# A change to a kernel

A Trainium2 kernel in raw Bass. Each change is traced through the code before it is run; then its result is given, and at the end why.

## The kernel

This version passes the check below. Parts that the changes do not touch are left out, as marked.

~~~python
import itertools
from contextlib import ExitStack
import concourse.bass as bass
from concourse import mybir
F32 = mybir.dt.float32
F32R = mybir.dt.float32r
BF16 = mybir.dt.bfloat16
I32 = mybir.dt.int32
U32 = mybir.dt.uint32
ALU = mybir.AluOpType
ACT = mybir.ActivationFunctionType
AX = mybir.AxisListType
# ... lines 13 to 27 left out
        self.up = (sem, by)
# ... lines 29 to 40 left out
def build_program(nc, A):
# ... lines 42 to 44 left out
    TB = L // P
    KD = D // P
# ... lines 47 to 54 left out
    GT = 4
    G = T // GT
    GW = GT * P
# ... lines 58 to 61 left out
    with ExitStack() as ctx:
# ... lines 63 to 73 left out
        psum = ctx.enter_context(nc.psum_tensor("psum", [P, 8, 512], F32))
# ... lines 75 to 88 left out
        sc = Chain(ctx.enter_context(nc.semaphore("scalar_own")))
# ... lines 90 to 97 left out
        def normalise(e, t, out):
            return e.tensor_scalar(out, x[:, t, :], mv[:, t, 0:1], rstd[:, t:t + 1], ALU.subtract, ALU.mult)
# ... lines 100 to 106 left out
        class Quantise:
# ... lines 108 to 136 left out
            def gpsimd(self, e):
                e.tensor_tensor(self.r, self.r, self.c, ALU.subtract).then_inc(*pl.up())
# ... lines 139 to 162 left out
        class QuantiseMax(Quantise):
# ... lines 164 to 166 left out
            def vector(self, e, step):
# ... lines 168 to 178 left out
                if step == 5:
                    e.wait_ge(*self.at)
                    e.scalar_tensor_tensor(out=self.r, in0=self.c, scalar=LEAST, in1=self.r, op0=ALU.max,
                                           op1=ALU.subtract).then_inc(*self.summed.up)
# ... lines 183 to 210 left out
        def ffn0(tag):
            with ExitStack() as scope:
# ... lines 213 to 334 left out
                with nc.Block() as block:
# ... lines 336 to 491 left out
                    def _(e):
                        def evacuate(p, i):
# ... lines 494 to 497 left out
                            e.activation(XT[p % 2][0][:, :, 2 * i * P:2 * (i + 1) * P],
                                         psum[:, 3, :].rearrange("p (k n) -> p k n", k=KD),
                                         ACT.Copy).then_inc(*xhi.up)
# ... lines 501 to 521 left out
                        def split_high(item, dst):
                            e.wait_ge(*raw_there(item))
                            e.activation(dst, raw(item)[:], ACT.Copy).then_inc(*split_hi.up)
# ... lines 525 to 546 left out
                        e.activation(b1[:].rearrange("p e c -> p (e c)"), psum[:, 0, 0:NE * C0], ACT.Copy).then_inc(
# ... lines 548 to 584 left out
                    def _(e):
# ... lines 586 to 592 left out
                        def gates(t):
                            if tag == "a":
                                e.wait_ge(*stat_in(t + 1))
                            small(e.scalar_tensor_tensor(out=junk, in0=x[:, t, :], scalar=mv[:, t, 0:1], in1=gdiff,
                                                         op0=ALU.subtract, op1=ALU.mult, accum_out=gate[:, t:t + 1]))
# ... lines 598 to 604 left out
                        def batch(k):
                            last = RUNS[k - 1][-1][0] + RUNS[k - 1][-1][1] if k else 0
                            for t0, n in RUNS[k]:
# ... lines 608 to 613 left out
                                e.tensor_tensor(ahead[:, run], sums[:, run], first[:, run], ALU.subtract).then_inc(*dv.up())
# ... lines 615 to 639 left out
                        def low_x(p, i):
# ... lines 641 to 643 left out
                            e.tensor_tensor(lo[:, :, cols], psum[:, 3, :].rearrange("p (k n) -> p k n", k=KD),
                                            hi[:, :, cols].bitcast(F32), ALU.subtract).then_inc(*xlo.up)
                        def split_low(item, dst, nth):
                            hi, lo = dst
                            e.wait_ge(*split_hi(nth))
                            e.tensor_tensor(lo, raw(item)[:], hi.bitcast(F32), ALU.subtract).then_inc(*split_vec.up)
                        def low(n):
                            hi, lo = HS[n % 3]
                            e.wait_ge(*hid_ok(n + 1))
                            e.tensor_tensor(lo[:], HB[n % 2][:], hi[:].bitcast(F32),
                                            ALU.subtract).then_inc(*low_ok.up)
# ... lines 655 to 702 left out
                        e.tensor_tensor(gdiff, RAW[0][:, D:2 * D], RAW[0][:, 0:D], ALU.subtract).then_inc(*gdiff_ok.up)
# ... lines 704 to 721 left out
                        e.tensor_tensor(b1rs[1][:], b1r[:], b1rs[0][:].bitcast(F32), ALU.subtract).then_inc(*lo_rows.up)
# ... lines 723 to 767 left out
                    def _(e):
                        def split(p):
# ... lines 770 to 774 left out
                            e.tensor_tensor(lo, raw(item)[:], hi.bitcast(F32),
                                            ALU.subtract).then_inc(*split_pool.up)
                        def split_low(k):
                            hi, lo = piece_dst(*AB[k])
                            e.wait_ge(*split_hi(4 + k + 1))
                            e.tensor_tensor(lo, raw(10 + k)[:], hi.bitcast(F32),
                                            ALU.subtract).then_inc(*split_pool.up)
# ... lines 782 to 897 left out
        def attn0():
            with ExitStack() as scope:
# ... lines 900 to 907 left out
                V, QT = ring(scope, "av", [P, NH * V1 + VW - V1], 4), ring(scope, "aqT", [P, 2 * KD, P], 3)
                QE, AT = ring(scope, "aqe", [P, KD, 2, P], 2), ring(scope, "aat", [P, NH, P], 2)
                ST, DN = ring(scope, "ast", [P, KD, HPP, VW], 2), ring(scope, "adn", [P, 2, NH], 2)
# ... lines 911 to 919 left out
                pat, po = (psum[:, 4, :], psum[:, 5, :]), psum[:, 6, :]
                quads = (pat[0], pat[1], po, pqk)
# ... lines 922 to 926 left out
                xn_ok, xhi, proj, min_ok, exp_ok = (event(n) for n in ("xn", "xhi", "a0_proj", "a0_min", "a0_exp"))
                v_ok, qk_ok, qkturn, qt_ok, qe_ok = (event(f"a0_{n}") for n in ("v", "qk", "qkturn", "qt", "qe"))
                sc_ok, st_ok, kv_ok, po_ok = (event(f"a0_{n}") for n in ("sc", "st", "kv", "po"))
# ... lines 930 to 968 left out
                with nc.Block() as block:
# ... lines 970 to 985 left out
                    def _(e):
# ... lines 987 to 992 left out
                        def spare(key):
                            if misc_use[key]:
                                e.wait_ge(*misc_free(misc_use[key]))
# ... lines 996 to 1044 left out
                        def heads_product(t):
                            qt, st, at, v = QT[t % 3], ST[t % 2], AT[t % 2], V[t % 4]
                            e.wait_ge(*st_ok(t + 1))
                            e.wait_ge(*at_vec(2 * t + 2))
                            for q in range(NH // 4):
                                k, h0 = q * 4 // HPP, q * 4 % HPP
                                e.matmul(po[:, q * P:(q + 1) * P],
                                         st[:, k, h0:h0 + 4, :].rearrange("p h e -> p (h e)"), qt[:, k, :],
# ... lines 1053 to 1055 left out
                            for h in range(NH):
                                r0 = h % 4 * VW
                                m = e.matmul(po[r0:r0 + VW, h // 4 * P:(h // 4 + 1) * P], v[:, h * V1:h * V1 + VW],
# ... lines 1059 to 1061 left out
                        def running_sum(t):
                            for k in range(KD):
                                m = e.matmul(kv[:, k, :], QK[t % 4][:, D + k * P:D + (k + 1) * P],
                                             V[t % 4][:, k * HPP * V1:(k + 1) * HPP * V1],
                                             start=(t % TB == 0 and k == 0), stop=(t % TB == TB - 1),
# ... lines 1067 to 1142 left out
                    def _(e):
                        def turned(key):
                            e.wait_ge(*misc_in(misc_use[key] + 1))
                        def weights(n, second):
# ... lines 1147 to 1152 left out
                            if kind == "plain":
                                turned(("w", i))
                                e.activation((wqkv1T, wo1T)[a][:], psk, ACT.Copy).then_inc(*misc_free.up)
                            if kind == "chunk":
                                turned(("w", i))
                                e.activation((wgT, wuT)[a][:, :, c * P:c * P + rows],
                                             misc[:, 0:KD * P].rearrange("p (k n) -> p k n", k=KD)[:, :, 0:rows],
                                             ACT.Copy).then_inc(*misc_free.up)
                            if kind == "down":
                                turned(("w", i))
                                e.activation(wdT[0:rows, c, a * P:(a + 1) * P], misc[0:rows, 0:P],
                                             ACT.Copy).then_inc(*misc_free.up)
                        def copy_scores(t, q):
# ... lines 1166 to 1168 left out
                            e.activation(four(AT[t % 2], q),
                                         quads[q].rearrange("p (k i n) -> p k i n", k=KD, i=2),
                                         ACT.Copy).then_inc(*at_act.up)
                        e.wait_ge(*stats_ok(0))
                        std_of(e, 0, T).then_inc(*std_ok.up)
                        for i in range(4):
                            out = wqkv0T[0][:, :, i * D:(i + 1) * D] if i < 3 else wo0T[0][:]
                            e.wait_ge(*w_turn(i + 1))
                            e.activation(out, pat[i % 2].rearrange("p (k n) -> p k n", k=KD),
                                         ACT.Copy).then_inc(*w_hi.up)
                        e.wait_ge(*ones_ok(1))
                        for n in range(T + 8):
                            if stage(n, 1):
# ... lines 1182 to 1185 left out
                                e.activation(XT[t % 2][0][:], misc[:, 0:D], ACT.Copy).then_inc(*xhi.up)
                            if stage(n, 2):
                                t = n - 2
                                e.wait_ge(*min_ok(t + 1))
                                e.activation(MN[:, 1, :], MN[:, 0, :], ACT.Exp).then_inc(*exp_ok.up)
# ... lines 1191 to 1193 left out
                                e.activation(V[t % 4][:, 0:NH * V1].rearrange("p (h e) -> p h e", e=V1)[:, :, 0:DH],
                                             pv[:, 0:D].rearrange("p (h e) -> p h e", h=NH),
                                             ACT.Copy).then_inc(*v_ok.up)
                            if stage(n, 5):
# ... lines 1198 to 1201 left out
                                e.activation(OS[t % 2][:], po, ACT.Copy).then_inc(*os_ok.up)
                            weights(n, False)
                            if stage(n, 3):
# ... lines 1205 to 1208 left out
                                e.activation(QT[t % 3][:], pqt.rearrange("p (j n) -> p j n", n=P),
                                             ACT.Copy).then_inc(*qt_ok.up)
                            if stage(n, 7):
# ... lines 1212 to 1215 left out
                                e.activation(AOT[t % 2][0][:], misc[:, 0:D], ACT.Copy).then_inc(*aohi.up)
# ... lines 1217 to 1221 left out
                    def _(e):
# ... lines 1223 to 1251 left out
                        def before(t):
                            st = ST[t % 2]
                            if t >= 2:
                                e.wait_ge(*po_ok(t - 1))
                            if t % TB == 0:
                                if t:
                                    e.wait_ge(*kv_ok(t))
                                e.memset(st[:], 0.0).then_inc(*st_ok.up)
                                return
                            e.wait_ge(*kv_ok(t))
                            e.tensor_tensor(st[:, :, :, 0:V1], kv.rearrange("p k (h e) -> p k h e", h=HPP),
                                            hmask[:, :, 0:V1].unsqueeze(1).to_broadcast([P, KD, HPP, V1]),
                                            ALU.mult).then_inc(*st_ok.up)
# ... lines 1265 to 1274 left out
                        for st in ST:
                            m = e.memset(st[:], 0.0)
# ... lines 1277 to 1279 left out
                        for i in range(4):
                            hi, lo = ([w[:, :, i * D:(i + 1) * D] for w in wqkv0T] if i < 3 else [w[:] for w in wo0T])
                            e.wait_ge(*w_hi(i + 1))
                            e.tensor_tensor(lo, pat[i % 2].rearrange("p (k n) -> p k n", k=KD), hi.bitcast(F32),
                                            ALU.subtract).then_inc(*w_lo.up)
# ... lines 1285 to 1289 left out
                        for n in range(T + 8):
# ... lines 1291 to 1294 left out
                            if stage(n, 1):
# ... lines 1296 to 1298 left out
                                e.tensor_tensor(lo[:], misc[:, 0:D], hi[:].bitcast(F32),
                                                ALU.subtract).then_inc(*misc_free.up)
# ... lines 1301 to 1311 left out
                            if stage(n, 2):
                                t = n - 2
                                e.wait_ge(*exp_ok(t + 1))
# ... lines 1315 to 1326 left out
                            if stage(n, 7):
# ... lines 1328 to 1330 left out
                                e.tensor_tensor(lo[:], misc[:, 0:D], hi[:].bitcast(F32),
                                                ALU.subtract).then_inc(*misc_free.up)
# ... lines 1333 to 1385 left out
                for ev in (xn_ok, xhi, min_ok, exp_ok, v_ok, qk_ok, qkturn, qt_ok, st_ok, kv_ok, po_ok, os_ok, oturn,
# ... lines 1387 to 1389 left out
        def ffn1(tag, store):
            with ExitStack() as scope:
# ... lines 1392 to 1404 left out
                pg, pu, px, ph, po = psum[:, 0:2, :], psum[:, 2:4, :], psum[:, 4, :], psum[:, 5:7, :], psum[:, 7, :]
# ... lines 1406 to 1427 left out
                with nc.Block() as block:
                    @block.tensor
                    def _(e):
# ... lines 1431 to 1469 left out
                        def down_high(t):
                            if t:
                                e.wait_ge(*u_ok(t))
                            for c in range(C1):
                                for i in range(2):
                                    e.matmul(po[:, 0:D], HT[t % 2][0][:, c * P:(c + 1) * P], wd[i][:, c, :],
                                             start=(c == i == 0), stop=False)
                        def down_low(t):
                            e.wait_ge(*hlo(t + 1))
                            for c in range(C1):
                                d = e.matmul(po[:, 0:D], HT[t % 2][1][:, c * P:(c + 1) * P], wd[0][:, c, :], start=False,
# ... lines 1481 to 1516 left out
                    def _(e):
# ... lines 1518 to 1522 left out
                        def high_x(t):
# ... lines 1524 to 1526 left out
                            e.activation(XT[t % 2][0][:], px[:, 0:D], ACT.Copy).then_inc(*xhi.up)
                        def low_x(t):
                            e.wait_ge(*xleft(t + 1))
                            e.activation(XT[t % 2][1][:], px[:, 0:D], ACT.Copy).then_inc(*xlo.up)
                        e.wait_ge(*stats_ok(0))
                        std_of(e, 0, T).then_inc(*std_ok.up)
                        e.activation(wg[0][:], wgT[:], ACT.Copy).then_inc(*whi_ok.up)
# ... lines 1534 to 1539 left out
                        e.activation(wu[0][:], wuT[:], ACT.Copy).then_inc(*whi_ok.up)
                        normal(3)
                        quantise_x(2).scalar(e)
                        e.activation(wd[0][:], wdT[:], ACT.Copy).then_inc(*whi_ok.up)
                        high_x(0)
                        low_x(0)
                        for t in range(T + LAG):
# ... lines 1547 to 1552 left out
                            if t >= LAG:
# ... lines 1554 to 1556 left out
                                e.activation(HT[m % 2][0][:], phf[:, 0:W1], ACT.Copy).then_inc(*hhi.up)
# ... lines 1558 to 1567 left out
                            if t >= LAG:
                                e.wait_ge(*hleft(m + 1))
                                e.activation(HT[m % 2][1][:], phf[:, 0:W1], ACT.Copy).then_inc(*hlo.up)
                    @block.vector
                    def _(e):
                        def residual(t):
                            e.wait_ge(*down_ok(t + 1))
                            e.scalar_tensor_tensor(out=x[:, t, :], in0=po[:, 0:D], scalar=0.5, in1=x[:, t, :],
# ... lines 1576 to 1618 left out
                    def _(e):
# ... lines 1620 to 1624 left out
                        def low_weights(n, w, full):
                            e.wait_ge(*whi_ok(n + 1))
                            e.tensor_tensor(w[1][:], full[:], w[0][:].bitcast(F32), ALU.subtract).then_inc(*wlo_ok.up)
# ... lines 1628 to 1662 left out
        def attn1():
            with ExitStack() as scope:
# ... lines 1665 to 1668 left out
                HG = 4
                NPR = HG // 2
                NG = NH // HG
                IC = L // GW
                KEY = [0, 0, 1]
                QRY = [0, 1, 0]
                NR = HG * GT
                UNITS = nb * NG * IC
                SPU = TB * HG
                MPU = HG * GT * IC
                ORDER = ("m s0 m s1 v0 m s2 m s3 v1").split()
                HEAD = [1, 0, 3, 2]
                HC = GW // 2
                BEHIND = 5
                LEAD = MPU // 4 + BEHIND - 1
                XN, XT = ring(scope, "sxn", [P, D], 2), sb("sxT", [P, KD, GW], scope=scope)
                PART = ring(scope, "spart", [P, 2, GW], 2, F32R)
                VB = ring(scope, "sv", [P, TB, NH * V1 + VW - V1], 2)
                KS, QS = ring(scope, "sks", [P, NPR, L], 2, F32R), ring(scope, "sqs", [P, NPR, L], 2, F32R)
                ones = sb("sones", [2, HALF], F32R, scope)
                PR, OT = ring(scope, "spr", [P, HG, GW], 2), sb("sot", [P, GW], scope=scope)
                MX, MXP = ring(scope, "smx", [P, NR], 2), ring(scope, "smxp", [P, NR, IC], 2)
                MB = ring(scope, "smb", [NR, 2, P], 2, F32R)
                RD, AO = ring(scope, "srd", [P, GT, HG], 2), sb("sao", [P, TB, D], scope=scope)
                XT0 = AO[:].rearrange("p t d -> p (t d)").rearrange("p (g k n) -> p g k n", g=IC, k=KD)
                AOT = ring(scope, "saoT", [P, D], 2)
                parts = nc.dram_tensor("q_parts", [2, D, L * nb], F32).ap()
                maxima = nc.dram_tensor("row_maxima", [UNITS, 2, NR, P], F32).ap()
                spare = [psum[:, i, :] for i in range(4)]
                first_in = [event(f"f0_raw_in{g}", 16) for g in range(IC)]
                st = [psum[:, 4 + i, :] for i in range(3)]
                po = psum[:, 7, :]
                part_out = [event(f"a1_part_out{i}", 16) for i in range(2)]
                stack_in = [event(f"a1_stack_in{i}", 16) for i in range(2)]
                max_in = [event(f"a1_max_in{i}", 16) for i in range(2)]
                pm_in, pm_free = event("a1_pm_in"), [event(f"a1_pm_free{i}") for i in range(4)]
                def turned_x(b, g):
                    return XT0[:, g] if b == 0 else XT[:]
                def part_buffer(b, g, o):
                    return g % 2 if b == 0 else o
                def part_number(b, g, o):
                    return o * IC + g if b == 0 else (b * IC + g) * KD + o
                def parts_out(b, g, o):
                    return part_out[part_buffer(b, g, o)]((o * IC + g) // 2 + 1 if b == 0 else b * IC + g + 1)
                def first_keys():
                    for t in range(TB + 2):
                        if t < TB:
                            yield ("norm", 0, t)
                        if t >= 2:
                            yield ("turn", 0, t - 2)
                        g, i = divmod(t - 2, GT)
                        if g >= 0 and i == GT - 1:
                            yield ("parts", 0, g, 0)
                            if g:
                                yield ("stack", 0, g - 1)
                    yield ("stack", 0, IC - 1)
                xn_ok, part0 = event("a1_xn"), event("a1_part0")
                mx_ok, fill_ok, ones_in = event("a1_mx"), event("a1_fill"), event("a1_ones_in", 16)
                st_ok, exp_ok, pv_ok, ot_ok = (event(f"a1_{n}") for n in ("st", "exp", "pv", "ot"))
                def project_steps(b):
                    for g in range(IC):
                        for t in range(g * GT, (g + 1) * GT):
                            yield ("norm", b, t)
                            yield ("turn", b, t)
                        for o in range(KD):
                            yield ("parts", b, g, o)
                        for t in range(g * GT, (g + 1) * GT):
                            yield ("value", b, t)
                def output_steps(u):
                    b, ic = u // (NG * IC), u % IC
                    for t in range(ic * GT, (ic + 1) * GT):
                        yield ("ao", b, t)
                        yield ("wo", b, t)
                LAST = (UNITS - 1) * TB
# ... lines 1743 to 1751 stand in the diff
                    u, r = divmod(m, MPU)
                    if u == 0:
                        jc, pr, i, a = r // (2 * GT * NPR), r // (2 * GT) % NPR, r // 2 % GT, r % 2
                    else:
                        pr, i, jc, a = r // (2 * GT * IC), r // (2 * IC) % GT, r // 2 % IC, r % 2
                    return u, r, pr, i, jc, a
                def plan():
# ... lines 1759 to 1770 stand in the diff
                    for u in range(UNITS):
                        b, g, ic = u // (NG * IC), u // IC % NG, u % IC
                        if ic == 0:
                            if g == NG - 1:
                                yield from aside
                            if u // IC + 1 < nb * NG:
                                yield ("stack", u // IC + 1, None)
                        if (g, ic) == (0, 1) and b + 1 < nb:
                            aside = project_steps(b + 1)
                        put = output_steps(u - 1) if u and (u - 1) // IC % NG == NG - 1 else iter(())
                        for jt in range(TB):
                            j = u * TB + jt
                            for step in ORDER:
                                if step[0] == "s":
                                    yield ("score", j, int(step[1]))
                                if step[0] == "v" and j:
                                    yield ("pv", j - 1, int(step[1]))
                                if step == "m":
                                    if m % MPU == BEHIND and m <= UNITS * MPU + BEHIND:
                                        yield ("extremes", m // MPU - 1)
                                    if m < UNITS * MPU:
                                        yield ("max", m)
                                    m += 1
                            if jt == 0 and u:
                                yield ("end", u - 1)
                            if jt == 1 and u:
                                yield ("tail", u - 1)
                            if jt > 0:
                                yield from itertools.islice(aside, 1)
                            if jt > 1:
                                yield from itertools.islice(put, 1)
                        yield from put
                    for half in range(2):
                        yield ("pv", UNITS * TB - 1, half)
                    yield ("end", UNITS - 1)
                    yield ("tail", UNITS - 1)
                    first = TB - GT
                    yield ("ao", nb - 1, first)
                    for t in range(first, TB):
# ... lines 1810 to 1826 stand in the diff
                        e.wait_ge(*fill_ok(1))
                        for ks in KS:
                            for pr in range(NPR):
                                for i in range(2):
                                    e.dma_start(ks[HALF * i + KR:HALF * i + KM, pr, :].bitcast(F32).rearrange("p (c n) -> p c n", n=HALF),
                                                ones[:].bitcast(F32).unsqueeze(1).to_broadcast([2, L // HALF, HALF])).then_inc(*ones_in.up)
                        for what in plan():
                            kind, *at = what
                            if kind == "parts":
                                b, g, o = at
                                col, i = b * L + g * GW, part_buffer(b, g, o)
                                e.wait_ge(*read(what))
                                e.dma_start(parts[:, o * P:(o + 1) * P, col:col + GW].rearrange("s p n -> p s n"),
                                            PART[i][:].bitcast(F32)).then_inc(*part_out[i].up)
                            if kind == "stack":
                                n, part_of = at
                                b, g = divmod(n, NG)
                                first, count = (0, IC) if part_of is None else (part_of, 1)
                                cols = slice(first * GW, (first + count) * GW)
                                o = g * HG * DH // P
# ... lines 1847 to 1853 stand in the diff
                                            "(r i f) n -> i f r n", i=2, f=DH)[:, :, :, cols]
                                        for i in range(2):
                                            row = HALF * i + j * DH
                                            e.dma_start(dst[row:row + DH, :, cols].bitcast(F32), src[i]).then_inc(
                                                *(first_in[first] if n == 0 else stack_in[n % 2]).up)
                            if kind == "extremes":
                                u = at[0]
                                ic, n = u % IC, u // IC
                                e.wait_ge(*read(what))
                                e.dma_start(maxima[u].rearrange("j r n -> r j n"), MB[u % 2][:].bitcast(F32)).then_inc(
                                    *max_in[u % 2].up)
                                e.wait_ge(*max_in[u % 2](3 * (u // 2) + 1))
                                for i in range(2):
                                    e.dma_start(QS[n % 2][HALF * i + KR:HALF * i + KM, :, ic * GW:(ic + 1) * GW].bitcast(F32).rearrange(
                                                    "j r (t n) -> j r t n", n=P),
                                                maxima[u].rearrange("j (r i t) n -> i j r t n", i=2, t=GT)[i]).then_inc(
                                        *max_in[u % 2].up)
# ... lines 1871 to 1876 stand in the diff
                        for what in plan():
                            kind, *at = what
                            if kind == "turn":
                                b, t = at
                                n, ps = b * TB + t, bank(what)
                                e.wait_ge(*xn_ok(n + 1))
                                free(what)
                                for k in range(KD):
                                    m = e.transpose(ps[:, k * P:(k + 1) * P], XN[n % 2][:, k * P:(k + 1) * P], ident[:])
                                m.then_inc(*pm_in.up)
                            if kind == "parts":
                                b, g, o = at
                                e.wait_ge(*read(("turn", b, g * GT + GT - 1)))
                                free(what)
# ... lines 1891 to 1904 stand in the diff
                                rows = slice(HALF * a, HALF * a + KR)
                                if u == 0 and r % (MPU // IC) == 0:
                                    e.wait_ge(*first_in[jc](4 * NPT))
                                if r == 0 and u and u % IC == 0:
                                    e.wait_ge(*stack_in[n % 2](stacked(n)))
                                free(what)
                                e.matmul(bank(what), QS[n % 2][rows, pr, q0:q0 + P],
                                         KS[n % 2][rows, pr, jc * GW:(jc + 1) * GW], start=True, stop=True,
                                         tile_position=(HALF * a, 0)).then_inc(*pm_in.up)
                            if kind == "extremes":
                                u = at[0]
                                e.wait_ge(*mx_ok(u + 1))
                                free(what)
                                e.transpose(bank(what)[0:NR, 0:P], MX[u % 2][:], ident[:]).then_inc(*pm_in.up)
                            if kind == "score":
                                j, i = at
                                u, jt = divmod(j, TB)
                                n, ic, pr, a, s = u // IC, u % IC, HEAD[i] // 2, HEAD[i] % 2, score_number(j, i)
# ... lines 1923 to 1929 stand in the diff
                                    out, ready = bank(what), pm_in
                                else:
                                    if s >= 3:
                                        e.wait_ge(*exp_ok(s - 2))
                                    out, ready = st[s % 3], st_ok
                                e.matmul(out, KS[n % 2][rows, pr, jt * P:(jt + 1) * P],
                                         QS[n % 2][rows, pr, ic * GW:(ic + 1) * GW], start=True, stop=True,
                                         tile_position=(HALF * a, 0)).then_inc(*ready.up)
                            if kind == "pv":
                                j, half = at
                                u, jt = divmod(j, TB)
                                b, g = u // (NG * IC), u // IC % NG
# ... lines 1942 to 1949 stand in the diff
                                for hq in range(HG):
                                    c0 = (g * HG + hq) * V1
                                    m = e.matmul(po[32 * hq:32 * hq + VW, cols], VB[b][:, jt, c0:c0 + VW],
                                                 PR[j % 2][:, hq, cols], start=(jt == half == 0), stop=(jt == TB - 1),
                                                 tile_position=(0, 32 * hq), skip_group_check=True)
# ... lines 1955 to 1961 stand in the diff
                                m.then_inc(*pm_in.up)
                            if kind == "ao":
                                b, t = at
                                e.wait_ge(*read(("tail", (b * NG + NG - 1) * IC + t // GT)))
                                free(what)
                                for k in range(KD):
                                    m = e.transpose(bank(what)[:, k * P:(k + 1) * P], AO[:, t, k * P:(k + 1) * P],
                                                    ident[:])
                                m.then_inc(*pm_in.up)
                            if kind == "wo":
                                b, t = at
                                e.wait_ge(*read(("ao", b, t)))
                                free(what)
                                for k in range(KD):
                                    m = e.matmul(bank(what)[:, 0:D], AOT[t % 2][:, k * P:(k + 1) * P], wo1T[:, k, :],
                                                 start=(k == 0), stop=(k == KD - 1))
                                m.then_inc(*pm_in.up)
                    @block.scalar
                    def _(e):
                        e.wait_ge(*stats_ok(0))
                        std_of(e, 0, T).then_inc(*std_ok.up)
                        e.wait_ge(*fill_ok(1))
                        for what in plan():
                            kind, *at = what
                            if kind == "turn":
                                b, t = at
                                e.wait_ge(*made(what))
                                if b and t and t % GT == 0:
                                    e.wait_ge(*made(("value", b, t - 1)))
                                e.activation(turned_x(b, t // GT)[:, :, t % GT * P:(t % GT + 1) * P],
                                             bank(what)[:, 0:D].rearrange("p (k n) -> p k n", k=KD),
                                             ACT.Copy).then_inc(*pm_free[use[what] % 4].up)
                            if kind == "parts":
                                b, g, o = at
                                e.wait_ge(*made(what))
                                i = part_buffer(b, g, o)
                                before = parts_out(b, g, o)[1] - part_out[i](1)[1]
                                if before > part_out[i](0)[1]:
                                    e.wait_ge(part_out[i].sem, before)
                                e.activation(PART[i][:, 0, :], bank(what), ACT.Copy).then_inc(*part0.up)
                            if kind == "value":
                                b, t = at
                                e.wait_ge(*made(what))
# ... lines 2005 to 2016 stand in the diff
                                else:
                                    e.wait_ge(*st_ok(s + 1))
                                    src, done = st[s % 3], exp_ok
                                e.activation(PR[j % 2][:, HEAD[i], :], src, ACT.Exp,
# ... lines 2021 to 2027 stand in the diff
                            if kind == "ao":
                                b, t = at
                                e.wait_ge(*made(what))
                                if t >= 2:
                                    e.wait_ge(*made(("wo", b, t - 2)))
                                elif b:
                                    e.wait_ge(*made(("wo", b - 1, TB - 2 + t)))
                                e.activation(AOT[t % 2][:], bank(what)[:, 0:D], ACT.Copy).then_inc(
                                    *pm_free[use[what] % 4].up)
                    @block.vector
                    def _(e):
                        e.wait_ge(*std_ok(1))
                        rstd_of(e, 0, T)
                        for what in plan():
                            kind, *at = what
                            if kind == "norm":
                                n = at[0] * TB + at[1]
                                if n >= 2:
                                    e.wait_ge(*made(("turn", (n - 2) // TB, (n - 2) % TB)))
                                normalise(e, n, XN[n % 2][:]).then_inc(*xn_ok.up)
                            if kind == "parts":
                                b, g, o = at
# ... lines 2050 to 2056 stand in the diff
                                if r == 0 and u >= 2:
                                    e.wait_ge(*mx_ok(u - 1))
                                out = MXP[u % 2][:].rearrange("p (r a i) c -> p r i c a", r=NPR, a=2)
                                e.tensor_reduce(out[:, pr, i, jc, a:a + 1],
                                                bank(what), AX.X, ALU.max).then_inc(*pm_free[use[what] % 4].up)
                                if r == MPU - 1:
                                    for k in range(4):
                                        e.wait_ge(*read(("max", at[0] - k)))
                                    if u >= 2:
                                        e.wait_ge(*made(("extremes", u - 2)))
                                    e.tensor_reduce(MX[u % 2][:], MXP[u % 2][:], AX.X, ALU.max,
                                                    negate=True).then_inc(*mx_ok.up)
                            if kind == "extremes":
                                u = at[0]
                                ps = bank(what)[0:NR, 0:P]
                                e.wait_ge(*made(what))
                                if u >= 2:
                                    e.wait_ge(*max_in[u % 2](3 * (u // 2)))
                                e.tensor_copy(MB[u % 2][:, 0, :], ps).then_inc(*dv.up())
                                e.wait_ge(*dv.now())
                                e.tensor_tensor(MB[u % 2][:, 1, :], ps, MB[u % 2][:, 0, :].bitcast(F32),
                                                ALU.subtract).then_inc(*pm_free[use[what] % 4].up)
                            if kind == "tail":
                                u = at[0]
                                b, g, ic = u // (NG * IC), u // IC % NG, u % IC
                                w = bank(what).rearrange("p (t h e) -> p t h e", t=GT, h=HG)
                                e.wait_ge(*made(what))
                                e.reciprocal(RD[u % 2][:], w[:, :, :, DH]).then_inc(*dv.up())
                                e.wait_ge(*dv.now())
                                if b and g == 0:
                                    e.wait_ge(*made(("ao", b - 1, ic * GT + GT - 1)))
                                e.tensor_tensor(
                                    AO[:, ic * GT:(ic + 1) * GT, g * HG * DH:(g + 1) * HG * DH].rearrange(
                                        "p t (h e) -> p t h e", h=HG), w[:, :, :, 0:DH],
                                    RD[u % 2][:].unsqueeze(3).to_broadcast([P, GT, HG, DH]),
                                    ALU.mult).then_inc(*pm_free[use[what] % 4].up)
                            if kind == "wo":
                                b, t = at
                                n = b * TB + t
                                e.wait_ge(*made(what))
                                e.tensor_tensor(x[:, n, :], bank(what)[:, 0:D], x[:, n, :], ALU.add).then_inc(
                                    *pm_free[use[what] % 4].up)
                                e.wait_ge(*read(what))
                                tile_stats(e, n)
                    @block.gpsimd
                    def _(e):
                        for v in VB:
                            e.memset(v[:, :, NH * V1:], 0.0)
                            e.memset(v[:, :, 0:NH * V1].rearrange("p t (h e) -> p t h e", e=V1)[:, :, :, DH:V1],
                                     1.0).then_inc(*pl.up())
                        e.wait_ge(*pl.now())
                        e.tensor_scalar(ones[:], ident[0:2, 0:1].to_broadcast([2, HALF]), 0.0, 1.0, ALU.mult,
                                        ALU.add).then_inc(*fill_ok.up)
                std_ok.close(1)
                stats_ok.close(T)
        constants()
        ffn0("a")
        attn0()
        ffn0("b")
        ffn1("a", False)
        attn1()
        ffn1("b", True)
_INS = ['L0_attn_x', 'L0_attn_Wq', 'L0_attn_Wk', 'L0_attn_Wv', 'L0_attn_Wo', 'L0_ffn_gate_w', 'L0_ffn_w1',
# ... lines 2120 to 2137 left out
~~~

## The check

Each version is built for the chip and then run in the instruction-level simulator with its race detector on. The run must end, and the outputs must be finite and agree with the reference within bounds. A version can fail by a data race, a semaphore race, a deadlock, NaN or inf, wrong values, a read of memory that it has not written, or a refusal by the build. The simulator fills memory that was never written with NaN and refuses most reads of bytes that still belong to an earlier tile. The race detector takes semaphore waits and drains, with what follows from them, as order. Queue order serves between TensorE's matmuls and transposes, except in the row-tile case below; on another engine it does not order a compute instruction's write after an earlier compute instruction's read, whatever the distance. It also counts as data races, when nothing orders them, two engines on one PSUM bank and 32-partition quadrant, reads included; two matmuls from different row tiles of one tiling mode into one bank and quadrant; and two Pool instructions in which different Q7 cores both read or both write the same 16 partitions, the cores being counted from each operand's start partition. A wait on an engine's compute instruction covers its earlier compute instructions. Most reads of SBUF or PSUM bytes last written under another tensor's name are refused, padding included.

## Change 1, to the kernel above

~~~diff
--- before.py
+++ after.py
@@ -1743,9 +1743,13 @@
                 def fourth(j, i):
                     return j >= LAST and i == HG - 1
                 def score_number(j, i):
-                    return j * HG + i - max(j - LAST, 0)
+                    return TB + j * HG + i - max(j - LAST, 0)
                 def exps_before(j):
-                    return j * HG - max(j - LAST, 0)
+                    return TB + j * HG - max(j - LAST, 0)
+                def halves_done(n):
+                    return KD * IC + n
+                def sums_read(u):
+                    return KD * IC + u
                 def stacked(n):
                     return (n // 2 + n % 2) * 4 * NPT
                 def max_of(m):
@@ -1759,12 +1763,13 @@
                     yield from first_keys()
                     for t in range(GT):
                         yield ("value", 0, t)
-                    late = iter([("value", 0, t) for t in range(GT, TB)] + [("parts", 0, g, 1) for g in range(IC)])
+                    late = iter([what for g in range(IC) for what in (
+                        *(("value", 0, t) for t in range(GT + 3 * g, GT + 3 * g + 3)), ("parts", 0, g, 1))])
                     for m in range(MPU + LEAD):
                         if m > MPU and m % MPU == BEHIND:
                             yield ("extremes", m // MPU - 1)
                         yield ("max", m)
-                        if m % 4 == 3:
+                        if m % 5 == 4:
                             yield from itertools.islice(late, 1)
                     m = MPU + LEAD
                     aside = iter(())
@@ -1810,17 +1815,35 @@
                         if t + 1 < TB:
                             yield ("ao", nb - 1, t + 1)
                         yield ("wo", nb - 1, t)
+                def early(what):
+                    return what[0] in ("parts", "value") and what[1] == 0
                 use = {}
                 for what in plan():
+                    if early(what):
+                        continue
                     if what[0] in ("turn", "parts", "value", "extremes", "max", "tail", "ao", "wo") or (
                             what[0] == "score" and fourth(*what[1:])):
                         use[what] = len(use)
                 def bank(key):
+                    if early(key):
+                        return po if key[0] == "parts" else st[key[2] % 3]
                     return spare[use[key] % 4]
                 def read(key):
+                    if early(key):
+                        return ot_ok(part_number(*key[1:]) + 1) if key[0] == "parts" else exp_ok(key[2] + 1)
                     return pm_free[use[key] % 4](use[key] // 4 + 1)
                 def made(key):
+                    if early(key):
+                        return pv_ok(part_number(*key[1:]) + 1) if key[0] == "parts" else st_ok(key[2] + 1)
                     return pm_in(use[key] + 1)
+                def made_up(key):
+                    if early(key):
+                        return (pv_ok if key[0] == "parts" else st_ok).up
+                    return pm_in.up
+                def read_up(key):
+                    if early(key):
+                        return (ot_ok if key[0] == "parts" else exp_ok).up
+                    return pm_free[use[key] % 4].up
                 with nc.Block() as block:
                     @block.sync
                     def _(e):
@@ -1847,7 +1870,7 @@
                                 for last in range(max(first + count - 2, 0), first + count):
                                     e.wait_ge(*parts_out(b, last, o))
                                 if n >= 2:
-                                    e.wait_ge(*st_ok((n - 1) * IC * SPU))
+                                    e.wait_ge(*st_ok(TB + (n - 1) * IC * SPU))
                                 for dst, which in ((KS[n % 2], KEY), (QS[n % 2], QRY)):
                                     for j, part in enumerate(which):
                                         src = parts[part, g * HG * DH:(g + 1) * HG * DH, b * L:(b + 1) * L].rearrange(
@@ -1871,6 +1894,11 @@
                     @block.tensor
                     def _(e):
                         def free(key):
+                            if early(key):
+                                n = part_number(*key[1:]) if key[0] == "parts" else key[2] - 2
+                                if n > 0:
+                                    e.wait_ge(*(ot_ok if key[0] == "parts" else exp_ok)(n))
+                                return
                             k = use[key]
                             if k >= 4:
                                 e.wait_ge(*pm_free[k % 4](k // 4))
@@ -1891,14 +1919,14 @@
                                 for k in range(KD):
                                     m = e.matmul(bank(what), wqkv1T[:, k, o * P:(o + 1) * P], turned_x(b, g)[:, k, :],
                                                  start=(k == 0), stop=(k == KD - 1))
-                                m.then_inc(*pm_in.up)
+                                m.then_inc(*made_up(what))
                             if kind == "value":
                                 b, t = at
                                 free(what)
                                 for k in range(KD):
                                     m = e.matmul(bank(what)[:, 0:D], turned_x(b, t // GT)[:, k, t % GT * P:(t % GT + 1) * P],
                                                  wqkv1T[:, k, :], start=(k == 0), stop=(k == KD - 1))
-                                m.then_inc(*pm_in.up)
+                                m.then_inc(*made_up(what))
                             if kind == "max":
                                 u, r, pr, i, jc, a = max_of(at[0])
                                 n, q0 = u // IC, (u % IC * GT + i) * P
@@ -1923,7 +1951,7 @@
                                 rows = slice(HALF * a, HALF * a + KM)
                                 if jt == 0 and i == 0:
                                     e.wait_ge(*max_in[u % 2](3 * (u // 2) + 3))
-                                if s == 0:
+                                if j == i == 0:
                                     e.wait_ge(*ones_in(4 * NPR))
                                 if fourth(j, i):
                                     free(what)
@@ -1942,8 +1970,7 @@
                                 cols = slice(half * HC, (half + 1) * HC)
                                 if jt == half == 0:
                                     e.wait_ge(*read(("value", b, TB - 1)))
-                                    if u:
-                                        e.wait_ge(*ot_ok(u))
+                                    e.wait_ge(*ot_ok(sums_read(u)))
                                 e.wait_ge(*exp_ok(exps_before(j + 1)))
                                 if j >= LAST:
                                     e.wait_ge(*read(("score", j, HG - 1)))
@@ -1955,7 +1982,7 @@
                                 m.then_inc(*pv_ok.up)
                             if kind == "tail":
                                 u = at[0]
-                                e.wait_ge(*ot_ok(u + 1))
+                                e.wait_ge(*ot_ok(sums_read(u + 1)))
                                 free(what)
                                 for i in range(GT):
                                     m = e.transpose(bank(what)[:, i * P:(i + 1) * P], OT[:, i * P:(i + 1) * P], ident[:])
@@ -2005,12 +2032,12 @@
                                 e.activation(
                                     VB[b][:, t, 0:NH * V1].rearrange("p (h e) -> p h e", e=V1)[:, :, 0:DH],
                                     bank(what)[:, 0:D].rearrange("p (h e) -> p h e", h=NH),
-                                    ACT.Copy).then_inc(*pm_free[use[what] % 4].up)
+                                    ACT.Copy).then_inc(*read_up(what))
                             if kind == "score":
                                 j, i = at
                                 s = score_number(j, i)
                                 if j >= 2 and i == 0:
-                                    e.wait_ge(*pv_ok(2 * (j - 1)))
+                                    e.wait_ge(*pv_ok(halves_done(2 * (j - 1))))
                                 if fourth(j, i):
                                     e.wait_ge(*made(what))
                                     src, done = bank(what), pm_free[use[what] % 4]
@@ -2021,7 +2048,7 @@
                                              scale=float(DH) ** -0.5).then_inc(*done.up)
                             if kind == "end":
                                 u = at[0]
-                                e.wait_ge(*pv_ok(2 * (u + 1) * TB))
+                                e.wait_ge(*pv_ok(halves_done(2 * (u + 1) * TB)))
                                 if u:
                                     e.wait_ge(*made(("tail", u - 1)))
                                 e.activation(OT[:], po, ACT.Copy).then_inc(*ot_ok.up)
@@ -2050,7 +2077,7 @@
                                 i = part_buffer(b, g, o)
                                 e.wait_ge(*part0(part_number(b, g, o) + 1))
                                 e.tensor_tensor(PART[i][:, 1, :], bank(what), PART[i][:, 0, :].bitcast(F32),
-                                                ALU.subtract).then_inc(*pm_free[use[what] % 4].up)
+                                                ALU.subtract).then_inc(*read_up(what))
                             if kind == "max":
                                 u, r, pr, i, jc, a = max_of(at[0])
                                 e.wait_ge(*made(what))
~~~

### Trace

1. Hunks in diff order.
 - `score_number`, `exps_before`: add TB. New `halves_done`, `sums_read` add KD*IC.
 - `plan`: the `late` list goes from all values then all parts to three values plus one part per g, drawn at `m % 5 == 4`.
 - `early`, `use`, `bank`, `read`, `made`, `made_up`, `read_up`: batch-0 parts move to `po` (bank 7) with `pv_ok`/`ot_ok`; batch-0 values move to `st[t % 3]` (banks 4 to 6) with `st_ok`/`exp_ok`. They leave the `spare` ring (banks 0 to 3).
 - Sync `stack`: the `st_ok` wait gains TB.
 - Tensor: `free` gets an early branch; parts and value use `made_up`; the ones wait tests `j == i == 0`; pv waits `ot_ok(sums_read(u))` without `if u`; tail uses `sums_read`.
 - Scalar: value uses `read_up`; `pv_ok` waits use `halves_done`.
 - Vector: parts uses `read_up`.

2. Sizes. L, D and NH are set in lines left out. The `HG` heads sit in slots of 512/(GT*HG) = 32 with column DH read, so DH < 32. `first_keys` gives parts o=0 and `late` gives o=1, so KD = 2. The new `late` covers t from GT to GT+3*IC-1; it equals GT..TB-1 exactly when 4+3*IC = 4*IC, so IC = 4, TB = 16. No printed line fixes L. The ring sizes fit L = 2048 and the literal 3 is written for it, so the trace goes on with IC = 4; another IC would break the list, and this remains a small doubt.

3. Does `late` run out before it is needed? MPU = 4*4*4 = 64, LEAD = 64/4+5-1 = 20, so m runs 0..83. `m % 5 == 4` hits 4, 9, ..., 79: 16 draws. Items: 4*(3+1) = 16. All are drawn. The order is values 4,5,6, part (0,0,1), values 7,8,9, part (0,1,1), ..., values 13,14,15, part (0,3,1). Nothing is lost; the draws fit with none to spare.

4. Numbering of parts. `part_number(0,g,o)` = o*4+g. `first_keys` gives numbers 0..3, `late` gives 4..7, in that order. Tensor's `pv_ok` reaches 1..8 in order, vector's `ot_ok` 1..8. Buffers are g%2, with `parts_out` counts (o*4+g)//2+1: unchanged order, so 1,1,2,2,3,3,4,4. `stack` for n = 2 needs o = 1; it is yielded at u = 4, long after. Matches.

5. Is bank 7 safe between successive parts? Tensor: `free` gives n = part_number, waits `ot_ok(n)` for n > 0. Part 1 waits for 1, meaning vector has finished part 0. Vector's read itself follows `part0(part_number + 1)`, raised by scalar's copy of the same bank. So scalar's read, vector's read and the next matmul are in a chain, and no two engines are on the bank at once. For part 7, `ot_ok(7)`. Closed by `e.wait_ge(*part0(part_number(b, g, o) + 1))`.

6. Handover of bank 7 to pv. The first pv has u = 0: `ot_ok(sums_read(0))` = 8, all eight vector reads. Its `start` clears the written-bits per quadrant and bank, as the Trainium skill's PSUM page states, so bits left by the parts matmuls do not matter; the four hq matmuls of half 0 cover the four quadrants. For u = 1: 9, which is `end(0)`'s increment. Tail u waits 8+u+1. The last tail waits 8+UNITS. Consistent.

7. Can `ot_ok` be met by the wrong engine's increment? Vector raises 1..8, scalar raises from 9. `end(0)` waits `pv_ok(halves_done(2*TB))` = 8+32 = 40, and the first pv waited for 8 on `ot_ok`. Every scalar increment is thus after all vector increments. `pv_ok` and `st_ok` are raised by tensor alone, `exp_ok` by scalar alone. No count can be met two ways.

8. Values in banks 4 to 6. Order is t = 0..15. `made` = `st_ok(t+1)`, `read` = `exp_ok(t+1)`. `free`: n = t-2, so t = 3 waits `exp_ok(1)`, the read of value 0 in the same bank st[0]. t = 2 has n = 0 and st[2] is untouched. t = 15 waits 13, value 12, st[0]. Correct.

9. Handover to scores. First score s = 16 uses st[1], waits `exp_ok(14)`, value 13, also st[1]. s = 17 waits 15 (value 14, st[2]); s = 18 waits 16 (value 15, st[0]); s = 19 waits 17, score 16. The row tiles of a score therefore never overlap another write in the bank. Scalar waits `st_ok(s+1)` = 17 for s = 16: sixteen values plus one score. Closed by `e.wait_ge(*exp_ok(s - 2))`.

10. pv on exps: `exps_before(1)` = 16+4 = 20, the values plus four exps of j = 0. In the last unit, j = LAST+2 gives 16+4*(LAST+3)-3, since each of LAST..LAST+2 keeps one exp off this semaphore. Both functions shift alike. Scalar at j = 2: `pv_ok(8+2)` = both halves of j = 0 done, freeing PR[0]. Right. `end(u)`: 8+32*(u+1).

11. Stack n = 2: `st_ok(16 + IC*SPU)` = 16+256, all scores of the first stack. It is issued at u = 4 before any score of that u, so it can be met. Without TB it would have passed early; the term is there.

12. Is V written before pv reads it? `read(("value", 0, 15))` is `exp_ok(16)`, scalar's last V write. VB's fills precede through `fill_ok(1)` on scalar. Batch 1 is not early and still uses `pm_free`.

13. XT0 shares AO. Late values read all of XT0; the first four parts waited on each group's last turn, and tensor runs the plan in order. Vector's first write to AO is tail 0, after `made(("tail", 0))`, a later tensor instruction than every value and part. Ordered.

14. Ring of spare banks. `use` is recomputed without early keys, and every remaining raiser (turn, max, extremes, fourth score, tail, ao, wo, batch-1 parts and values) is in it; `pm_in` rises once per entry in plan order. Is a stray `use[what]` left for an early key? Tensor uses `made_up`, scalar value and vector parts use `read_up`, scalar parts only raises `part0`. None stays. Vector's final reduce waits `read(("max", m - k))` for the last four: still its own increments.

15. Are banks 4 to 7 still in use by ffn1? Vector and scalar begin after `stats_ok(0)`, raised past the last residual read of bank 7; the residual follows the down matmuls, which follow the hidden reads. The first turn waits `xn_ok`, which follows that chain, and the first part waits the turn's read. Ordered.

16. Deadlock? Sync, tensor, scalar and vector walk the same plan. Each new wait names an earlier plan entry: part n on part n-1's vector read, value t on t-3's scalar read, pv u=0 on parts drawn by m = 79. Scalar's PART wait is on earlier DMAs, whose sync entries precede. No cycle. The ones wait with `j == i == 0` fires once at the first score, as before.

17. Weighing. The riskiest access is the first pv into bank 7 after the parts, closed by `e.wait_ge(*ot_ok(sums_read(u)))`; next the first scores in banks 4 to 6, closed by the TB shift. The remaining doubt is the unprinted L against the literal 3. The forecast is a pass.

Verdict before the run: it passes the check (chance of passing: 93 in 100).

### Result

The version passed the check.

## Why change 1 passed

A near version failed with a semaphore race:

~~~text
SemaphoreRace: The program ends on core 0 but no engine of the core is ordered after these semaphore increments. Wait for each on core 0 before the program ends (a plain Pool drain also waits for Pool's own DMAs):
  semaphore $251 a1_ones_in: SP (I-22995) (incremented it to 16), SP (I-22996) (incremented it to 32), SP (I-22997) (incremented it to 48), 4 more, and last SP (I-23002) (incremented it to 128)
~~~

From that version to this one:

~~~diff
--- before.py
+++ after.py
@@ -1952,5 +1952,5 @@
                                 if jt == 0 and i == 0:
                                     e.wait_ge(*max_in[u % 2](3 * (u // 2) + 3))
-                                if s == 0:
+                                if j == i == 0:
                                     e.wait_ge(*ones_in(4 * NPR))
                                 if fourth(j, i):
~~~

`score_number` now starts at TB because the sixteen batch-0 values take the first `st_ok`/`exp_ok` counts, so every line that used s as "first score" or as a count had to move with it. Counts such as `st_ok(TB + (n - 1) * IC * SPU)` did. The easiest to miss was the guard on `e.wait_ge(*ones_in(4 * NPR))`. The first score has j = i = 0 but s = TB, so `if s == 0:` never holds, while `if j == i == 0:` holds once.

The near version kept the old guard. Its message reports `a1_ones_in` raised from 16 to 128 by SP with no engine ordered after it. That is eight DMAs (two KS buffers, NPR = 2, two halves), exactly what `ones_in(4 * NPR)` waits for. The rule comes from the message: some engine of the core must be ordered after each DMA increment before the program ends. The unguarded scores would also read KS rows that these DMAs write; the message does not report that pair, and its effect on a chip is not run.

The bank handovers hold too. The first pv waits `ot_ok(8)`, after the vector's last reads of the parts in `po`, and the first score in `st[1]` waits `exp_ok(14)`, the read of value 13.

The trace in hindsight. The forecast was right. Step 1 listed the decisive guard, and step 16 gave it one sentence, that it "fires once at the first score"; steps 6 to 11 carried the other counts. Step 13 errs in a detail: the late values are t = 4 to 15 and read only groups 1 to 3 of `XT0`, while group 0 is read by values 0 to 3 and by the parts; its conclusion, which covers every value and part, stands. Step 2 inferred L = 2048 from a literal 3 because L is not printed; the pass settles that door, since another IC would give values out of range or leave values undone. The near version's eight increments agree with NPR = 2. Step 15, on `stats_ok(0)` and the preceding phase, rested on left-out lines; the pass supports it in the simulator only.

To carry over. When a counter is given an offset because other work now shares its semaphore, check every test of that counter against a constant, such as a first-time guard, as well as the wait counts: a guard that never fires removes its wait.
